# A change to a kernel

A Trainium2 kernel in raw Bass. Each change is traced through the code before it is run; then its result is given, and at the end why.

## The inputs

From the reference program:

~~~python
kernel_name = 'mk_vit_tower_d1_tok_img768_r4_dde462'
~~~

The reference program's inputs, by name, type and shape:

~~~text
x: float32 [2, 3, 64, 64]
L0_tok_ln_gamma: float32 [144]
L0_tok_ln_beta: float32 [144]
L0_tok_W: float32 [144, 192]
L0_tok_b: float32 [192]
L0_attn_W_attn: float32 [192, 576]
L0_attn_b_attn: float32 [576]
L0_attn_W_proj: float32 [192, 192]
L0_attn_b_proj: float32 [192]
L0_ffn_router_w: float32 [192, 4]
L0_ffn_router_b: float32 [4]
L0_ffn_w1: float32 [4, 192, 192]
L0_ffn_b1: float32 [4, 192]
L0_ffn_w2: float32 [4, 192, 192]
L0_ffn_b2: float32 [4, 192]
~~~

## The kernel

This version passes the check below. Parts that the changes do not touch are left out, as marked.

~~~python
import concourse.bass as bass
from concourse import mybir
from contextlib import ExitStack
def vit_tower(nc, x, tok_gamma, tok_beta, tok_w, tok_b, w_attn, b_attn, w_proj, b_proj,
              router_w, router_b, w1, b1, w2, b2, out):
    fp32 = mybir.dt.float32
    fp32r = mybir.dt.float32r
    bf16 = mybir.dt.bfloat16
    ALU = mybir.AluOpType
    ACT = mybir.ActivationFunctionType
    AX = mybir.AxisListType
    P = 128
    B, C, IMG, _ = x.shape
    PATCH = 4
    SHIFT = PATCH // 2
    G = IMG // PATCH
    ROWS = C * PATCH
    KINDS = 3
    FK = ROWS * PATCH
    F = KINDS * FK
    FB = F - P
    D = tok_w.shape[1]
    DB = D - P
    S = G * G
    TPB = S // P
    NT = B * TPB
    TOK = B * S
    H = 12
    HS = D // H
    HG = 4
    NG = H // HG
    UNITS = B * NG
    PAIRS = H // 2
    SLOT = 4 * HS
    NE, HID = router_w.shape[1], w1.shape[2]
    NH = NE * HID
    HC = NH // P
    TOK_EPS = 1e-5
# ... lines 39 to 44 stand in the diff
        def sb(name, shape, dt=fp32):
            return ctx.enter_context(nc.sbuf_tensor(name, shape, dt))
        def sem(name):
            return ctx.enter_context(nc.semaphore(name))
# ... lines 49 to 51 left out
        patches = sb("patches", [B * G, G, F])
        tokens = sb("tokens", [P, NT, F])
        tokw_a = sb("tokw_a", [P, D])
        tokw_b = sb("tokw_b", [FB + 1, D])
        gb_a = sb("gb_a", [P, 2])
# ... lines 57 to 64 stand in the diff
        w1_b = sb("w1_b", [DB + 1, NH])
        w2_sb = sb("w2_sb", [P, HC, D])
        b2_sb = sb("b2_sb", [NE, D])
        ident = sb("ident", [P, P])
        ident_r = sb("ident_r", [P, P], fp32r)
        ident_b = sb("ident_b", [P, P], bf16)
# ... lines 71 to 76 stand in the diff
        mv = sb("mv", [P, NT, 2])
        var_eps = sb("var_eps", [P, NT])
        rstd = sb("rstd", [P, NT])
        xn = sb("xn", [P, NT, D])
        xt_a = sb("xt_a", [P, TOK])
# ... lines 82 to 89 stand in the diff
        v_aug = sb("v_aug", [P, NT, H, 2 * HS])
        neg_max = sb("neg_max", [P, 2, TPB, HG])
# ... lines 92 to 101 stand in the diff
        onehot_t = sb("onehot_t", [NE, TOK])
        others_t = sb("others_t", [NE, TOK], bf16)
        hidden = sb("hidden", [P, B, HC, S])
        skip = sb("skip", [P, NT, D])
# ... lines 106 to 131 stand in the diff
        def small_use(what):
            w = 0 if what in SMALL[0] else 1
            return w, SMALL[w].index(what)
        img_in, up_in, zero_in = sem("img_in"), sem("up_in"), sem("zero_in")
        pad_done = sem("pad_done")
        patches_done = sem("patches_done")
        tokens_in = [sem(f"tokens_in{t}") for t in range(NT)]
        tokw_in, qkvw_in, projw_in, rw_in = sem("tokw_in"), sem("qkvw_in"), sem("projw_in"), sem("rw_in")
        w1_in, w2_in = sem("w1_in"), sem("w2_in")
        consts = sem("consts")
        idents = sem("idents")
        ones_set = sem("ones_set")
        dve_step = sem("dve_step")
        pool_step = sem("pool_step")
# ... lines 146 to 152 stand in the diff
        maxt_done = sem("maxt_done")
        exp_done = sem("exp_done")
# ... lines 155 to 161 stand in the diff
        result_done = sem("result_done")
        out_done = sem("out_done")
# ... lines 164 to 172 stand in the diff
            for b in range(B):
# ... lines 174 to 187 stand in the diff
            sp.wait_ge(out_done, 16 * NT)
        @block.gpsimd
        def _(pool):
            step = [0]
            def link(ins):
                step[0] += 1
                ins.then_inc(pool_step, 1)
                pool.wait_ge(pool_step, step[0])
            link(nc.gpsimd.memset(ident[:], 0.0))
            link(nc.gpsimd.affine_select(out=ident[:], in_=ident[:], compare_op=ALU.not_equal, fill=1.0,
                                         base=0, pattern=[[-1, P]], channel_multiplier=1))
            nc.gpsimd.tensor_copy(ident_b[:], ident[:]).then_inc(idents, 1)
            link(nc.gpsimd.memset(minus_half[:], -0.5))
# ... lines 201 to 206 stand in the diff
            nc.gpsimd.affine_select(out=head_rows[:], in_=head_rows[:], compare_op=ALU.not_equal,
                                    fill=1.0, base=-HG, pattern=[[-1, HG], [0, P]],
                                    channel_multiplier=1).then_inc(consts, 1)
            link(nc.gpsimd.memset(expert_rows[:], 0.0))
            ev = expert_rows[:].rearrange("e (f n) -> e f n", f=NE)
            nc.gpsimd.affine_select(out=ev, in_=ev, compare_op=ALU.not_equal, fill=OFF, base=0,
                                    pattern=[[-1, NE], [0, HID]], channel_multiplier=1).then_inc(consts, 1)
# ... lines 214 to 232 stand in the diff
                pool.wait_ge(var_done, n_rstd[0])
                s = slice(TPB * b, TPB * b + TPB)
                nc.gpsimd.tensor_tensor(rstd[:, s], var_eps[:, s], minus_half[:], ALU.pow).then_inc(rstd_done, 1)
            def causal(u):
                pool.wait_ge(exp_done, u + 1)
                on = probs[:, u % 2, 0:HG * S].rearrange("p (g q) -> p g q", g=HG)[:, :, 0:P]
                off = probs[:, u % 2, HG * S:].rearrange("p (g q) -> p g q", g=HG)
                for blk in (on, off):
# ... lines 241 to 258 stand in the diff
                rows = x[b, :, SHIFT:IMG - SHIFT, :].rearrange("c (i r) w -> i c (r w)", r=PATCH)
                act.dma_start(img_up[B + b:B * G:B, :, :].rearrange("i (c r) w -> i c (r w)", c=C),
                              rows).then_inc(up_in, 16)
            act.dma_start(first_up[:, :, SHIFT:PATCH, :], x[:, :, 0:SHIFT, :]).then_inc(up_in, 16)
# ... lines 263 to 275 stand in the diff
                return w
            def tok_turned(t):
                w = small_in(("tok_t", t))
                nc.scalar.activation(ft_a[:, cols(t)], small[w][:, 0:P], ACT.Identity, bias=gb_a[:, 1:2],
                                     scale=gb_a[:, 0:1]).then_inc(ft_done, 1)
                nc.scalar.activation(ft_b[0:FB, cols(t)], small[w][0:FB, P:2 * P], ACT.Identity,
                                     bias=gb_b[:, 1:2], scale=gb_b[:, 0:1]).then_inc(ft_done, 1)
            def turned_copy(what, dst_a, dst_b, done):
                w = small_in(what)
                t = what[1]
                nc.scalar.activation(dst_a[:, cols(t)], small[w][:, 0:P], ACT.Copy).then_inc(done, 1)
                nc.scalar.activation(dst_b[0:DB, cols(t)], small[w][0:DB, P:2 * P], ACT.Copy).then_inc(done, 1)
            def split_high(t):
                a, n = big_use(("qkv", t))
                act.wait_ge(big_full[a], n + 1)
                if t >= 2:
                    a2, n2 = big_use(("turn", t - 2))
# ... lines 293 to 303 stand in the diff
                act.wait_ge(big_full[a], n + 1)
                nc.scalar.activation(qk_t[:, 0:8, cols(t)],
                                     big[a][:, 0:2 * 512].rearrange("p (n q) -> p n q", n=8),
                                     ACT.Copy).then_inc(turned, 1)
            def max_rows(u):
                w = small_in(("max_t", u))
                if u >= 2:
                    a, n = big_use(("expo", u - 2))
                    act.wait_ge(big_full[a], n + 1)
                src = small[w][0:2 * HG, 0:P].bitcast(bf16)
                nc.scalar.activation(max_t[:, u % 2, :], src, ACT.Copy).then_inc(maxt_done, 1)
            def exps(u):
                a, n = big_use(("expo", u))
                act.wait_ge(big_full[a], n + 1)
                if u >= 2:
                    w, m = small_use(("pv", u - 2))
                    act.wait_ge(small_full[w], m + 1)
                nc.scalar.activation(probs[:, u % 2, :], big[a][:, :], ACT.Exp, scale=SCALE).then_inc(exp_done, 1)
            def gelu(b):
                a, n = big_use(("hidden", b))
# ... lines 324 to 347 stand in the diff
            def link(ins):
                step[0] += 1
                ins.then_inc(dve_step, 1)
                dve.wait_ge(dve_step, step[0])
            def small_in(what):
                w, n = small_use(what)
                dve.wait_ge(small_full[w], n + 1)
                return w
            def big_in(what):
# ... lines 357 to 367 stand in the diff
                return patches[:, j0:G, FK * k:FK * k + FK].rearrange("p j (r c) -> p j r c", c=PATCH)
            dve.wait_ge(img_in, 16 * B)
            nc.vector.tensor_copy(patch_view(0), img[:].rearrange("p r (j c) -> p j r c", c=PATCH))\
                .then_inc(patches_done, 1)
# ... lines 372 to 381 left out
            def normalise(src, b, eps, width):
# ... lines 383 to 389 left out
                for t in ts:
                    last = nc.vector.bn_aggr(mv[:, t, :], stats[:, t, :])
# ... lines 392 to 395 left out
                nc.vector.tensor_scalar(var_eps[:, ts[0]:ts[-1] + 1], mv[:, ts[0]:ts[-1] + 1, 1], eps, None,
                                        ALU.add).then_inc(var_done, 1)
                n_rstd[0] += 1
                dve.wait_ge(rstd_done, n_rstd[0])
                for t in ts:
                    nc.vector.tensor_scalar(xn[:, t, 0:width], src(t), mv[:, t, 0:1], rstd[:, t:t + 1],
# ... lines 402 to 417 stand in the diff
                                      big[a][:, 2 * 512:3 * 512].rearrange("p (n q) -> p n q", n=4))\
                    .then_inc(turned, 1)
            def maxima(u):
                a = big_in(("scores", u))
                if u >= 2:
                    w, n = small_use(("max_t", u - 2))
                    dve.wait_ge(small_full[w], n + 1)
                p = u % 2
                nc.vector.tensor_reduce(neg_max[:, p, 0, :],
                                        big[a][:, 2 * 512:3 * 512].rearrange("p (g k) -> p g k", g=HG),
                                        AX.X, ALU.max, negate=True).then_inc(max_done, 1)
                nc.vector.tensor_reduce(neg_max[:, p, 1, :],
                                        big[a][:, 0:2 * 512].rearrange("p (g k) -> p g k", g=HG),
                                        AX.X, ALU.max, negate=True).then_inc(max_done, 1)
                dve.wait_ge(max_done, 2 * u + 2)
# ... lines 433 to 513 stand in the diff
                }[stage]
            def ready(what):
                w, n = small_use(what)
                if n:
                    pe.wait_ge(*read_by(SMALL[w][n - 1]))
                return w
            def big_ready(what):
                a, n = big_use(what)
                if n:
                    pe.wait_ge(*read_by(BIG[2 * (n - 1) + a]))
                return a
            def mm(o, l, r, start=True, stop=True, **k):
                return nc.tensor.matmul(o, l, r, start=start, stop=stop, **k)
            def turn(what, src, width):
                w = ready(what)
                nc.tensor.transpose(small[w][:, 0:P], src[:, 0:P], ident[:])
                nc.tensor.transpose(small[w][0:width - P, P:2 * P], src[:, P:width], ident[:])\
                    .then_inc(small_full[w], 1)
            def rows_out(what, xa, xb, wa, wb, width):
                w = ready(what)
                t = what[1]
                mm(small[w][:, 0:width], xa[:, cols(t)], wa, stop=False)
                mm(small[w][:, 0:width], xb[:, cols(t)], wb, start=False).then_inc(small_full[w], 1)
            def qkv(t):
                a = big_ready(("qkv", t))
                pe.wait_ge(x2t_done, 2 * t + 2)
                for o, c0, c1 in ((0, 0, 2 * D), (512, 2 * D, 3 * D)):
                    mm(big[a][:, o:o + c1 - c0], xt_a[:, cols(t)], qkvw_a[:, c0:c1], stop=False)
                    last = mm(big[a][:, o:o + c1 - c0], xt_b[:, cols(t)], qkvw_b[:, c0:c1], start=False)
# ... lines 543 to 550 stand in the diff
                        halves[:, t % 2, 2 * n:2 * n + 2, :, :].rearrange("p n s d -> p (n s d)"), ident_r[:])
                last.then_inc(big_full[a], 1)
# ... lines 553 to 555 left out
            def scores(u):
# ... lines 557 to 575 left out
            def max_rows(u):
                w = ready(("max_t", u))
                pe.wait_ge(max_split, u + 1)
                for i in range(TPB):
                    last = nc.tensor.transpose(
                        small[w][0:2 * HG, 64 * i:64 * i + 64].bitcast(bf16),
                        max_parts[:, u % 2, i, :, :].rearrange("p s g -> p (s g)"), ident_b[:])
                last.then_inc(small_full[w], 1)
            def shifted_scores(u):
# ... lines 585 to 595 left out
                for k0, js in ((P, (0, 2)), (0, (0, 2)), (0, (1, 3)), (P, (1, 3))):
                    if (k0, js[0]) == (P, 1):
                        pe.wait_ge(even_shifted, u + 1)
                    for j in js:
                        hd = HG * g + j
                        last = mm(place(j, k0), qk(hd, 1, b, k0, k0 + P), qk(hd, 0, b, k0, S),
                                  start=False, skip_group_check=True)
                    if (k0, js[0]) == (P, 0):
                        last.then_inc(even_shifted, 1)
                last.then_inc(big_full[a], 1)
            def values(u):
# ... lines 607 to 629 stand in the diff
                    mm(o, expert_rows[:, P * c:P * c + P], others_t[:, s], stop=False)
                    mm(o, w1_a[:, P * c:P * c + P], xt_a[:, s], start=False, stop=False)
                    last = mm(o, w1_b[:, P * c:P * c + P], xt_b[:, s], start=False)
                last.then_inc(big_full[a], 1)
            def experts_out(t):
# ... lines 635 to 637 left out
                mm(small[w][:, 0:D], onehot_t[:, cols(t)], b2_sb[:], stop=False)
                for c in range(HC):
# ... lines 640 to 697 stand in the diff
def kernel(**inputs):
    import numpy as _np
# ... lines 700 to 704 left out
    for name in _INS:
        a = _np.ascontiguousarray(inputs[name])
        arrays[f"in_{name}_dram"] = a
        args.append(nc.dram_tensor(f"in_{name}_dram", a.shape, _mybir.dt.from_np(a.dtype), kind="ExternalInput").ap())
# ... lines 709 to 712 left out
~~~

## The check

Each version is built for the chip and then run in the instruction-level simulator with its race detector on. The run must end, and the outputs must be finite and agree with the reference within bounds. A version can fail by a data race, a semaphore race, a deadlock, NaN or inf, wrong values, a read of memory that it has not written, or a refusal by the build. The simulator fills memory that was never written with NaN and refuses most reads of bytes that still belong to an earlier tile. The race detector takes semaphore waits and drains, with what follows from them, as order. Queue order serves between TensorE's matmuls and transposes, except in the row-tile case below; on another engine it does not order a compute instruction's write after an earlier compute instruction's read, whatever the distance. It also counts as data races, when nothing orders them, two engines on one PSUM bank and 32-partition quadrant, reads included; two matmuls from different row tiles of one tiling mode into one bank and quadrant; and two Pool instructions in which different Q7 cores both read or both write the same 16 partitions, the cores being counted from each operand's start partition. A wait on an engine's compute instruction covers its earlier compute instructions. Most reads of SBUF or PSUM bytes last written under another tensor's name are refused, padding included.

## Change 1, to the kernel above

~~~diff
--- before.py
+++ after.py
@@ -39,6 +39,7 @@
     EPS = 1e-5
     SCALE = float(HS) ** -0.5
     MASKED = -1e30
+    WARM = 24
     OFF = float(2 ** 30)
     ctx = ExitStack()
     with ctx:
@@ -57,8 +58,7 @@
         gb_b = sb("gb_b", [FB, 2])
         qkvw_a = sb("qkvw_a", [P, 3 * D])
         qkvw_b = sb("qkvw_b", [DB + 1, 3 * D])
-        projw_a = sb("projw_a", [P, D])
-        projw_b = sb("projw_b", [DB + 1, D])
+        projw = sb("projw", [P, NG, D])
         rw_a = sb("rw_a", [P, NE])
         rw_b = sb("rw_b", [DB + 1, NE])
         w1_a = sb("w1_a", [P, NH])
@@ -71,6 +71,8 @@
         later = sb("later", [P, P], bf16)
         head_rows = sb("head_rows", [2 * HG, HG, P], bf16)
         expert_rows = sb("expert_rows", [NE, NH], bf16)
+        ones = sb("ones", [P, 2 * HS])
+        warm = sb("warm", [P, 512], bf16)
         minus_half = sb("minus_half", [P, TPB])
         first_wins = sb("first_wins", [P, TPB, NE])
         stats = sb("stats", [P, NT, 6])
@@ -82,8 +84,6 @@
         xt_b = sb("xt_b", [DB + 1, TOK])
         ft_a = sb("ft_a", [P, TOK])
         ft_b = sb("ft_b", [FB + 1, TOK])
-        at_a = sb("at_a", [P, TOK])
-        at_b = sb("at_b", [DB + 1, TOK])
         h = sb("h", [P, NT, D])
         halves = sb("halves", [P, 2, 2 * H, 4, HS], fp32r)
         qk_t = sb("qk_t", [P, 2 * PAIRS, TOK], fp32r)
@@ -92,10 +92,8 @@
         max_parts = sb("max_parts", [P, 2, TPB, 2, HG], bf16)
         max_t = sb("max_t", [2 * HG, 2, S], bf16)
         probs = sb("probs", [P, 2, HG * (S + P)])
+        recip = sb("recip", [P, 2, S])
         ctx_t = sb("ctx_t", [P, B, NG, S])
-        recip = sb("recip", [P, NT, H])
-        ctx_n = sb("ctx_n", [P, NT, D])
-        logit = sb("logit", [P, NT, NE])
         best = sb("best", [P, NT])
         tie = sb("tie", [P, NT, NE])
         onehot = sb("onehot", [P, NT, NE])
@@ -106,26 +104,27 @@
         result = sb("result", [P, NT, D])
         big = [ctx.enter_context(nc.psum_tensor(f"big{i}", [P, 3 * 512], fp32)) for i in range(2)]
         small = [ctx.enter_context(nc.psum_tensor(f"small{i}", [P, 512], fp32)) for i in range(2)]
-        BIG = []
+        ORDER = []
         for b in range(B):
-            for t in (TPB * b, TPB * b + 1):
-                BIG += [("qkv", t), ("turn", t)]
-        for i in range(UNITS + 1):
-            BIG += [("scores", i)] * (i < UNITS) + [("expo", i - 1)] * (i >= 1)
-        BIG += [("hidden", b) for b in range(B)]
-        SMALL = [[], []]
-        for b in range(B):
-            for stage in ("tok_t", "tok"):
-                for t in (TPB * b, TPB * b + 1):
-                    SMALL[t % 2].append((stage, t))
-        for t in range(NT):
-            SMALL[t % 2].append(("x2_t", t))
-        for u in range(UNITS):
-            SMALL[0].append(("max_t", u))
-            SMALL[1].append(("pv", u))
-        for stage in ("ctx", "ctx_t", "proj", "x3_t", "route", "onehot_t", "y"):
-            for t in range(NT):
-                SMALL[t % 2].append((stage, t))
+            ORDER += [("tok_t", t) for t in (TPB * b, TPB * b + 1)]
+            ORDER += [("tok", t) for t in (TPB * b, TPB * b + 1)]
+        ORDER += [(stage, t) for stage in ("x2_t", "qkv", "turn") for t in range(TPB)]
+        between = {
+            0: [("x2_t", 2), ("x2_t", 3)],
+            1: [("qkv", 2), ("qkv", 3)],
+            2: [("turn", 2), ("turn", 3)],
+            6: [("proj", 0), ("proj", 1)],
+            7: [("x3_t", 0), ("x3_t", 1), ("route", 0)],
+        }
+        for i in range(UNITS + 3):
+            ORDER += [("scores", i)] * (i < UNITS) + between.get(i, [])
+            ORDER += [("max_t", i - 1)] * (1 <= i <= UNITS) + [("pv", i - 3)] * (i >= 3)
+            ORDER += [("expo", i - 1)] * (1 <= i <= UNITS)
+        ORDER += [("onehot_t", 0), ("proj", 2), ("proj", 3), ("hidden", 0), ("x3_t", 2), ("x3_t", 3),
+                  ("route", 1), ("y", 0), ("y", 1), ("onehot_t", 1), ("hidden", 1), ("y", 2), ("y", 3)]
+        BIG = [use for use in ORDER if use[0] in ("qkv", "turn", "scores", "expo", "hidden")]
+        SMALL = [[use for use in ORDER if use not in BIG and
+                  (use[0] == "pv" if use[0] in ("pv", "max_t") else use[1] % 2) == w] for w in range(2)]
         def big_use(what):
             n = BIG.index(what)
             return n % 2, n // 2
@@ -146,7 +145,7 @@
         var_done = sem("var_done")
         rstd_done = sem("rstd_done")
         xn_done = sem("xn_done")
-        ft_done, x2t_done, ctxt_done, x3t_done = (sem(n) for n in ("ft_done", "x2t_done", "ctxt_done", "x3t_done"))
+        ft_done, x2t_done, x3t_done = sem("ft_done"), sem("x2t_done"), sem("x3t_done")
         hi_done, lo_done = sem("hi_done"), sem("lo_done")
         turned = sem("turned")
         max_split = sem("max_split")
@@ -155,7 +154,6 @@
         causal_done = sem("causal_done")
         pv_out = sem("pv_out")
         even_scores, even_shifted = sem("even_scores"), sem("even_shifted")
-        ctxn_done = sem("ctxn_done")
         onehot_done, onehott_done = sem("onehot_done"), sem("onehott_done")
         hidden_done = sem("hidden_done")
         skip_done = sem("skip_done")
@@ -164,9 +162,14 @@
         big_full = [sem(f"big_full{i}") for i in range(2)]
         small_full = [sem(f"small_full{i}") for i in range(2)]
         h_in, h_out, logit_in, max_done = sem("h_in"), sem("h_out"), sem("logit_in"), sem("max_done")
+        warm_set, recip_done, proj_zero = sem("warm_set"), sem("recip_done"), sem("proj_zero")
         block = ctx.enter_context(nc.Block())
         def cols(t):
             return slice(P * t, P * t + P)
+        def regroup(queue, t):
+            i0 = B * (G // TPB) * (t % TPB) + t // TPB
+            queue.dma_start(tokens[:, t, :],
+                            patches[i0:i0 + B * (G // TPB) - 1:B, :, :]).then_inc(tokens_in[t], 16)
         @block.sync
         def _(sp):
             x_rows = x.rearrange("b c (i r) w -> b i c (r w)", r=PATCH)
@@ -174,14 +177,19 @@
                 sp.dma_start(img[b:B * G:B, :, :].rearrange("i (c r) w -> i c (r w)", c=C),
                              x_rows[b]).then_inc(img_in, 16)
             planes = tok_w.rearrange("(q c) n -> c q n", c=F // 16)
-            for c in range(F // 16):
-                dst = tokw_a[16 * c:16 * c + 16, :] if 16 * c < P else tokw_b[0:FB, :]
-                sp.dma_start(dst, planes[c]).then_inc(tokw_in, 16)
+            sp.dma_start(tokw_a[:], planes[0:P // 16]).then_inc(tokw_in, 16)
+            sp.dma_start(tokw_b[0:FB, :], planes[P // 16:]).then_inc(tokw_in, 16)
             sp.wait_ge(patches_done, 4)
-            for t in range(NT):
-                i0 = B * (G // TPB) * (t % TPB) + t // TPB
-                sp.dma_start(tokens[:, t, :],
-                             patches[i0:i0 + B * (G // TPB) - 1:B, :, :]).then_inc(tokens_in[t], 16)
+            for t in (0, 2):
+                regroup(sp, t)
+            sp.dma_start(qkvw_b[0:DB, :], w_attn[P:D, :]).then_inc(qkvw_in, 16)
+            w1_v = w1.rearrange("e d n -> d e n")
+            sp.dma_start(w1_a[:].rearrange("d (e n) -> d e n", e=NE), w1_v[0:P]).then_inc(w1_in, 16)
+            sp.dma_start(w1_b[0:DB, :].rearrange("d (e n) -> d e n", e=NE), w1_v[P:D]).then_inc(w1_in, 16)
+            sp.dma_start(w1_b[DB:DB + 1, :], b1.rearrange("e (a n) -> a (e n)", a=1)).then_inc(w1_in, 16)
+            sp.dma_start(w2_sb[:], w2.rearrange("e n d -> (e n) d").rearrange("(c p) d -> p c d", p=P))\
+                .then_inc(w2_in, 16)
+            sp.dma_start(b2_sb[:], b2).then_inc(w2_in, 16)
             for t in range(NT):
                 sp.wait_ge(result_done, t + 1)
                 sp.dma_start(out[t // TPB, cols(t % TPB), :], result[:, t, :]).then_inc(out_done, 16)
@@ -201,6 +209,7 @@
             link(nc.gpsimd.memset(later[:], 0.0))
             nc.gpsimd.affine_select(out=later[:], in_=later[:], compare_op=ALU.is_ge, fill=MASKED,
                                     base=0, pattern=[[-1, P]], channel_multiplier=1).then_inc(consts, 1)
+            nc.gpsimd.memset(projw[:], 0.0).then_inc(proj_zero, 1)
             link(nc.gpsimd.memset(head_rows[:], 0.0))
             link(nc.gpsimd.affine_select(out=head_rows[:], in_=head_rows[:], compare_op=ALU.not_equal,
                                          fill=1.0, base=0, pattern=[[-1, HG], [0, P]], channel_multiplier=1))
@@ -214,19 +223,7 @@
             for e in range(NE):
                 link(nc.gpsimd.memset(first_wins[:, :, e:e + 1], float(NE - e)))
             nc.gpsimd.memset(v_aug[:], 1.0).then_inc(consts, 1)
-            pool.dma_start(projw_a[:], w_proj[0:P, :]).then_inc(projw_in, 16)
-            pool.dma_start(projw_b[0:DB, :], w_proj[P:D, :]).then_inc(projw_in, 16)
-            pool.dma_start(projw_b[DB:DB + 1, :], b_proj.rearrange("(a n) -> a n", a=1)).then_inc(projw_in, 16)
-            pool.dma_start(rw_a[:], router_w[0:P, :]).then_inc(rw_in, 16)
-            pool.dma_start(rw_b[0:DB, :], router_w[P:D, :]).then_inc(rw_in, 16)
-            pool.dma_start(rw_b[DB:DB + 1, :], router_b.rearrange("(a n) -> a n", a=1)).then_inc(rw_in, 16)
-            w1_v = w1.rearrange("e d n -> d e n")
-            pool.dma_start(w1_a[:].rearrange("d (e n) -> d e n", e=NE), w1_v[0:P]).then_inc(w1_in, 16)
-            pool.dma_start(w1_b[0:DB, :].rearrange("d (e n) -> d e n", e=NE), w1_v[P:D]).then_inc(w1_in, 16)
-            pool.dma_start(w1_b[DB:DB + 1, :], b1.rearrange("e (a n) -> a (e n)", a=1)).then_inc(w1_in, 16)
-            pool.dma_start(w2_sb[:], w2.rearrange("e n d -> (e n) d").rearrange("(c p) d -> p c d", p=P))\
-                .then_inc(w2_in, 16)
-            pool.dma_start(b2_sb[:], b2).then_inc(w2_in, 16)
+            nc.gpsimd.memset(ones[:], 1.0).then_inc(consts, 1)
             n_rstd = [0]
             def rstds(b):
                 n_rstd[0] += 1
@@ -241,18 +238,28 @@
                     nc.gpsimd.affine_select(out=blk, in_=blk, compare_op=ALU.is_ge, fill=0.0, base=0,
                                             pattern=[[0, HG], [1, P]], channel_multiplier=-1)\
                         .then_inc(causal_done, 1)
+            def skips(b):
+                pool.wait_ge(xn_done, 2 * NT + TPB * b + TPB)
+                s = slice(TPB * b, TPB * b + TPB)
+                nc.gpsimd.tensor_tensor(skip[:, s, :], h[:, s, :], xn[:, s, 0:D], ALU.add)\
+                    .then_inc(skip_done, 1)
             rstds(0)
             rstds(1)
-            rstds(0)
-            rstds(1)
-            for u in range(UNITS):
-                causal(u)
-            rstds(0)
-            rstds(1)
-            for t in range(NT):
-                if t % TPB == 0:
-                    pool.wait_ge(xn_done, 2 * NT + t + TPB)
-                nc.gpsimd.tensor_tensor(skip[:, t, :], h[:, t, :], xn[:, t, :], ALU.add).then_inc(skip_done, 1)
+            pool.wait_ge(proj_zero, 1)
+            heads = w_proj.rearrange("(g j d) n -> j d g n", g=NG, j=HG)
+            for j in range(HG):
+                pool.dma_start(projw[2 * HS * j:2 * HS * j + HS, :, :], heads[j]).then_inc(projw_in, 16)
+            pool.dma_start(projw[HS:HS + 1, 0, :], b_proj.rearrange("(a n) -> a n", a=1)).then_inc(projw_in, 16)
+            pool.dma_start(rw_a[:], router_w[0:P, :]).then_inc(rw_in, 16)
+            pool.dma_start(rw_b[0:DB, :], router_w[P:D, :]).then_inc(rw_in, 16)
+            pool.dma_start(rw_b[DB:DB + 1, :], router_b.rearrange("(a n) -> a n", a=1)).then_inc(rw_in, 16)
+            for stage, n in ORDER:
+                if stage == "expo":
+                    causal(n)
+                if stage in ("tok", "proj") and n % TPB == TPB - 1:
+                    rstds(n // TPB)
+                if stage == "proj" and n % TPB == TPB - 1:
+                    skips(n // TPB)
         @block.scalar
         def _(act):
             for b in range(B):
@@ -263,13 +270,14 @@
             with nc.allow_non_contiguous_dma(reason="two small vectors"):
                 for n, vec in enumerate((tok_gamma, tok_beta)):
                     planes = vec.rearrange("(q c a) -> c q a", c=F // 16, a=1)
-                    for c in range(F // 16):
-                        dst = gb_a[16 * c:16 * c + 16, n:n + 1] if 16 * c < P else gb_b[0:FB, n:n + 1]
-                        act.dma_start(dst, planes[c]).then_inc(tokw_in, 16)
+                    act.dma_start(gb_a[:, n:n + 1], planes[0:P // 16]).then_inc(tokw_in, 16)
+                    act.dma_start(gb_b[0:FB, n:n + 1], planes[P // 16:]).then_inc(tokw_in, 16)
             act.dma_start(tokw_b[FB:FB + 1, :], tok_b.rearrange("(a n) -> a n", a=1)).then_inc(tokw_in, 16)
+            act.dma_start(qkvw_b[DB:DB + 1, :], b_attn.rearrange("(a n) -> a n", a=1)).then_inc(qkvw_in, 16)
+            act.wait_ge(patches_done, 4)
+            for t in (1, 3):
+                regroup(act, t)
             act.dma_start(qkvw_a[:], w_attn[0:P, :]).then_inc(qkvw_in, 16)
-            act.dma_start(qkvw_b[0:DB, :], w_attn[P:D, :]).then_inc(qkvw_in, 16)
-            act.dma_start(qkvw_b[DB:DB + 1, :], b_attn.rearrange("(a n) -> a n", a=1)).then_inc(qkvw_in, 16)
             def small_in(what):
                 w, n = small_use(what)
                 act.wait_ge(small_full[w], n + 1)
@@ -293,11 +301,12 @@
                     act.wait_ge(big_full[a2], n2 + 1)
                 q = big[a][:, 0:D].rearrange("p (n d) -> p n d", n=H)
                 k = big[a][:, D:2 * D].rearrange("p (n d) -> p n d", n=H)
-                for j in range(2):
-                    nc.scalar.activation(halves[:, t % 2, 0:H, j, :], q, ACT.Copy).then_inc(hi_done, 1)
-                    nc.scalar.activation(halves[:, t % 2, H:2 * H, 2 * j, :], k, ACT.Copy).then_inc(hi_done, 1)
+                nc.scalar.activation(halves[:, t % 2, 0:H, 0:2, :], q.unsqueeze(2).to_broadcast([P, H, 2, HS]),
+                                     ACT.Copy).then_inc(hi_done, 1)
+                nc.scalar.activation(halves[:, t % 2, H:2 * H, 0:4:2, :],
+                                     k.unsqueeze(2).to_broadcast([P, H, 2, HS]), ACT.Copy).then_inc(hi_done, 1)
                 v = big[a][:, 512:512 + D].rearrange("p (n d) -> p n d", n=H)
-                act.wait_ge(consts, 4)
+                act.wait_ge(consts, 5)
                 nc.scalar.activation(v_aug[:, t, :, 0:HS], v, ACT.Copy).then_inc(hi_done, 1)
             def turned_halves(t):
                 a, n = big_use(("turn", t))
@@ -324,24 +333,25 @@
                 act.wait_ge(big_full[a], n + 1)
                 nc.scalar.activation(hidden[:, b, :, :], big[a][:, :].rearrange("p (c q) -> p c q", c=HC),
                                      ACT.Gelu).then_inc(hidden_done, 1)
-            act.wait_ge(tokw_in, 16 * (3 * (F // 16) + 1))
-            for t in range(NT):
-                tok_turned(t)
-            act.wait_ge(ones_set, 3)
-            for t in range(NT):
-                turned_copy(("x2_t", t), xt_a, xt_b, x2t_done)
-            for t in range(NT):
-                split_high(t)
-                turned_halves(t)
-            for u in range(UNITS):
-                max_rows(u)
-                exps(u)
-            for t in range(NT):
-                turned_copy(("ctx_t", t), at_a, at_b, ctxt_done)
-            for t in range(NT):
-                turned_copy(("x3_t", t), xt_a, xt_b, x3t_done)
-            for b in range(B):
-                gelu(b)
+            act.wait_ge(tokw_in, 16 * 7)
+            act.wait_ge(ones_set, 2)
+            for stage, n in ORDER:
+                if stage == "tok_t":
+                    tok_turned(n)
+                if stage == "x2_t":
+                    turned_copy(("x2_t", n), xt_a, xt_b, x2t_done)
+                if stage == "qkv":
+                    split_high(n)
+                if stage == "turn":
+                    turned_halves(n)
+                if stage == "max_t":
+                    max_rows(n)
+                if stage == "expo":
+                    exps(n)
+                if stage == "x3_t":
+                    turned_copy(("x3_t", n), xt_a, xt_b, x3t_done)
+                if stage == "hidden":
+                    gelu(n)
         @block.vector
         def _(dve):
             step = [0]
@@ -357,11 +367,11 @@
                 a, n = big_use(what)
                 dve.wait_ge(big_full[a], n + 1)
                 return a
+            nc.vector.memset(warm[:], 0.0).then_inc(warm_set, 1)
             nc.vector.memset(first_up[:, :, 0:SHIFT, :], 0.0).then_inc(zero_in, 1)
             nc.vector.memset(patches[:, 0, 2 * FK:3 * FK], 0.0).then_inc(pad_done, 1)
             nc.vector.memset(ft_b[:], 1.0).then_inc(ones_set, 1)
             nc.vector.memset(xt_b[DB:DB + 1, :], 1.0).then_inc(ones_set, 1)
-            nc.vector.memset(at_b[DB:DB + 1, :], 1.0).then_inc(ones_set, 1)
             dve.wait_ge(idents, 1)
             nc.vector.tensor_copy(ident_r[:], ident[:]).then_inc(idents, 1)
             def patch_view(k, j0=0):
@@ -402,16 +412,15 @@
                                             ALU.subtract, ALU.mult).then_inc(xn_done, 1)
             def split_low(t):
                 a = big_in(("qkv", t))
-                dve.wait_ge(hi_done, 5 * t + 5)
+                dve.wait_ge(hi_done, 3 * t + 3)
                 q = big[a][:, 0:D].rearrange("p (n d) -> p n d", n=H)
                 k = big[a][:, D:2 * D].rearrange("p (n d) -> p n d", n=H)
-                for j in range(2):
-                    nc.vector.tensor_tensor(halves[:, t % 2, 0:H, 2 + j, :], q,
-                                            halves[:, t % 2, 0:H, 0, :].bitcast(fp32), ALU.subtract)\
-                        .then_inc(lo_done, 1)
-                    nc.vector.tensor_tensor(halves[:, t % 2, H:2 * H, 1 + 2 * j, :], k,
-                                            halves[:, t % 2, H:2 * H, 0, :].bitcast(fp32), ALU.subtract)\
-                        .then_inc(lo_done, 1)
+                wide = [P, H, 2, HS]
+                for x_, rows, slots in ((q, slice(0, H), slice(2, 4)), (k, slice(H, 2 * H), slice(1, 4, 2))):
+                    nc.vector.tensor_tensor(
+                        halves[:, t % 2, rows, slots, :], x_.unsqueeze(2).to_broadcast(wide),
+                        halves[:, t % 2, rows, 0, :].bitcast(fp32).unsqueeze(2).to_broadcast(wide),
+                        ALU.subtract).then_inc(lo_done, 1)
             def turned_halves(t):
                 a = big_in(("turn", t))
                 nc.vector.tensor_copy(qk_t[:, 8:2 * PAIRS, cols(t)],
@@ -433,81 +442,76 @@
                 link(nc.vector.tensor_copy(max_parts[:, p, :, 0, :], neg_max[:, p, :, :]))
                 nc.vector.tensor_tensor(max_parts[:, p, :, 1, :], neg_max[:, p, :, :],
                                         max_parts[:, p, :, 0, :], ALU.subtract).then_inc(max_split, 1)
-            def pv_copy(u):
+            def context(u):
                 w = small_in(("pv", u))
-                nc.vector.tensor_copy(ctx_t[:, u // NG, u % NG, :], small[w][:, 0:S]).then_inc(pv_out, 1)
-            def context(t):
-                w = small_in(("ctx", t))
-                acc = small[w][:, 0:NG * P].rearrange("p (n d) -> p n d", n=H)
-                link(nc.vector.reciprocal(recip[:, t, :], acc[:, :, HS]))
-                ins = nc.vector.tensor_tensor(
-                    ctx_n[:, t, :].rearrange("p (n d) -> p n d", n=H), acc[:, :, 0:HS],
-                    recip[:, t, :].unsqueeze(2).to_broadcast([P, H, HS]), ALU.mult)
-                ins.then_inc(ctxn_done, 1)
+                nc.vector.reciprocal(recip[:, u % 2, :], small[w][:, S:2 * S]).then_inc(recip_done, 1)
+                dve.wait_ge(recip_done, u + 1)
+                nc.vector.tensor_tensor(ctx_t[:, u // NG, u % NG, :], small[w][:, 0:S], recip[:, u % 2, :],
+                                        ALU.mult).then_inc(pv_out, 1)
             def attention_out(t):
                 w = small_in(("proj", t))
                 nc.vector.tensor_tensor(h[:, t, :], small[w][:, 0:D], h[:, t, :], ALU.add).then_inc(h_out, 1)
                 dve.wait_ge(h_out, t + 1)
-            def route(t):
-                w = small_in(("route", t))
-                nc.vector.tensor_copy(logit[:, t, :], small[w][:, 0:NE]).then_inc(logit_in, 1)
-                dve.wait_ge(logit_in, t + 1)
-                link(nc.vector.tensor_reduce(best[:, t:t + 1], logit[:, t, :], AX.X, ALU.max))
-                link(nc.vector.scalar_tensor_tensor(out=tie[:, t, :], in0=logit[:, t, :], scalar=best[:, t:t + 1],
-                                                    in1=first_wins[:, 0, :], op0=ALU.is_equal, op1=ALU.mult))
-                link(nc.vector.tensor_reduce(best[:, t:t + 1], tie[:, t, :], AX.X, ALU.max))
-                nc.vector.tensor_scalar(onehot[:, t, :], tie[:, t, :], best[:, t:t + 1], None,
-                                        ALU.is_equal).then_inc(onehot_done, 1)
-            def onehot_rows(t):
-                w = small_in(("onehot_t", t))
-                nc.vector.tensor_copy(onehot_t[:, cols(t)], small[w][0:NE, 0:P]).then_inc(onehott_done, 1)
-                nc.vector.tensor_scalar(others_t[:, cols(t)], small[w][0:NE, 0:P], 1.0, None,
+            def route(b):
+                w = small_in(("route", b))
+                s = slice(TPB * b, TPB * b + TPB)
+                logit = small[w][:, 0:TPB * NE].rearrange("p (t e) -> p t e", t=TPB)
+                top = best[:, s].unsqueeze(2).to_broadcast([P, TPB, NE])
+                link(nc.vector.tensor_reduce(best[:, s], logit, AX.X, ALU.max))
+                nc.vector.tensor_tensor(tie[:, s, :], logit, top, ALU.is_equal).then_inc(logit_in, 1)
+                dve.wait_ge(logit_in, b + 1)
+                link(nc.vector.tensor_tensor(tie[:, s, :], tie[:, s, :], first_wins[:], ALU.mult))
+                link(nc.vector.tensor_reduce(best[:, s], tie[:, s, :], AX.X, ALU.max))
+                nc.vector.tensor_tensor(onehot[:, s, :], tie[:, s, :], top, ALU.is_equal)\
+                    .then_inc(onehot_done, 1)
+            def onehot_rows(b):
+                w = small_in(("onehot_t", b))
+                s = slice(S * b, S * b + S)
+                nc.vector.tensor_scalar(others_t[:, s], small[w][0:NE, 0:S], 1.0, None,
                                         ALU.subtract).then_inc(onehott_done, 1)
+                nc.vector.tensor_copy(onehot_t[:, s], small[w][0:NE, 0:S]).then_inc(onehott_done, 1)
             def last_sum(t):
                 w = small_in(("y", t))
-                dve.wait_ge(skip_done, t + 1)
+                dve.wait_ge(skip_done, t // TPB + 1)
                 nc.vector.tensor_tensor(result[:, t, :], small[w][:, 0:D], skip[:, t, :],
                                         ALU.add).then_inc(result_done, 1)
             for b in range(B):
                 for t in (TPB * b, TPB * b + 1):
                     dve.wait_ge(tokens_in[t], 16)
                 normalise(lambda t: tokens[:, t, :], b, TOK_EPS, F)
-            for b in range(B):
-                for t in (TPB * b, TPB * b + 1):
-                    w = small_in(("tok", t))
-                    nc.vector.tensor_copy(h[:, t, :], small[w][:, 0:D]).then_inc(h_in, 1)
-                    dve.wait_ge(h_in, t + 1)
-                normalise(lambda t: h[:, t, :], b, EPS, D)
-            for t in range(NT):
-                split_low(t)
-                turned_halves(t)
-            for i in range(UNITS + 2):
-                if i < UNITS:
-                    maxima(i)
-                if i >= 2:
-                    pv_copy(i - 2)
-            for t in range(NT):
-                context(t)
-            for b in range(B):
-                for t in (TPB * b, TPB * b + 1):
-                    attention_out(t)
-                normalise(lambda t: h[:, t, :], b, EPS, D)
-            for t in range(NT):
-                route(t)
-            for t in range(NT):
-                onehot_rows(t)
-            for t in range(NT):
-                last_sum(t)
+            for stage, n in ORDER:
+                if stage == "tok":
+                    w = small_in(("tok", n))
+                    nc.vector.tensor_copy(h[:, n, :], small[w][:, 0:D]).then_inc(h_in, 1)
+                    dve.wait_ge(h_in, n + 1)
+                if stage == "proj":
+                    attention_out(n)
+                if stage in ("tok", "proj") and n % TPB == TPB - 1:
+                    normalise(lambda t: h[:, t, :], n // TPB, EPS, D)
+                if stage == "qkv":
+                    split_low(n)
+                if stage == "turn":
+                    turned_halves(n)
+                if stage == "scores":
+                    maxima(n)
+                if stage == "pv":
+                    context(n)
+                if stage == "route":
+                    route(n)
+                if stage == "onehot_t":
+                    onehot_rows(n)
+                if stage == "y":
+                    last_sum(n)
         @block.tensor
         def _(pe):
             def read_by(what):
                 stage, n = what
                 return {
                     "tok_t": (ft_done, 2 * n + 2), "tok": (h_in, n + 1), "x2_t": (x2t_done, 2 * n + 2),
-                    "qkv": (lo_done, 4 * n + 4), "turn": (turned, 2 * n + 2),
+                    "qkv": (lo_done, 2 * n + 2), "turn": (turned, 2 * n + 2),
                     "scores": (max_done, 2 * n + 2), "max_t": (maxt_done, n + 1),
                     "expo": (exp_done, n + 1), "pv": (pv_out, n + 1),
-                    "ctx": (ctxn_done, n + 1), "ctx_t": (ctxt_done, 2 * n + 2), "proj": (h_out, n + 1),
+                    "proj": (h_out, n + 1),
                     "x3_t": (x3t_done, 2 * n + 2), "route": (logit_in, n + 1),
                     "onehot_t": (onehott_done, 2 * n + 2), "hidden": (hidden_done, n + 1),
                     "y": (result_done, n + 1),
@@ -543,8 +547,8 @@
                 last.then_inc(big_full[a], 1)
             def turn_halves(t):
                 a = big_ready(("turn", t))
-                pe.wait_ge(lo_done, 4 * t + 4)
-                pe.wait_ge(hi_done, 5 * t + 5)
+                pe.wait_ge(lo_done, 2 * t + 2)
+                pe.wait_ge(hi_done, 3 * t + 3)
                 for n in range(2 * PAIRS):
                     last = nc.tensor.transpose(
                         big[a][:, P * n:P * n + P].bitcast(fp32r),
@@ -607,23 +611,26 @@
                 w = ready(("pv", u))
                 b, g = u // NG, u % NG
                 pe.wait_ge(causal_done, 2 * u + 2)
-                for k, (o, q0) in enumerate(((0, 0), (HG * S, P))):
-                    for j in range(HG):
-                        n = 2 * (j % 2) + j // 2
-                        pr = probs[:, u % 2, o + (S - q0) * n:o + (S - q0) * (n + 1)]
-                        last = mm(small[w][32 * j:32 * j + 32, q0:S], v_aug[:, TPB * b + k, HG * g + j, :], pr,
-                                  start=(k == 0), stop=(k == 1), skip_group_check=True)
+                for of_ones in (0, 1):
+                    for k, (o, q0) in enumerate(((0, 0), (HG * S, P))):
+                        for j in range(HG):
+                            n = 2 * (j % 2) + j // 2
+                            pr = probs[:, u % 2, o + (S - q0) * n:o + (S - q0) * (n + 1)]
+                            v = ones[:] if of_ones else v_aug[:, TPB * b + k, HG * g + j, :]
+                            last = mm(small[w][32 * j:32 * j + 32, S * of_ones + q0:S * of_ones + S], v, pr,
+                                      start=(k == 0), stop=(k == 1), skip_group_check=True)
                 last.then_inc(small_full[w], 1)
-            def context_rows(t):
-                w = ready(("ctx", t))
+            def project(t):
+                w = ready(("proj", t))
                 b = t // TPB
                 pe.wait_ge(pv_out, NG * (b + 1))
                 for g in range(NG):
-                    last = nc.tensor.transpose(small[w][:, P * g:P * g + P], ctx_t[:, b, g, cols(t % TPB)], ident[:])
+                    last = mm(small[w][:, 0:D], ctx_t[:, b, g, cols(t % TPB)], projw[:, g, :], start=(g == 0),
+                              stop=(g == NG - 1))
                 last.then_inc(small_full[w], 1)
             def hidden_in(b):
                 a = big_ready(("hidden", b))
-                pe.wait_ge(onehott_done, 2 * TPB * (b + 1))
+                pe.wait_ge(onehott_done, 2 * b + 2)
                 s = slice(S * b, S * b + S)
                 for c in range(HC):
                     o = big[a][:, S * c:S * c + S]
@@ -640,58 +647,64 @@
                     last = mm(small[w][:, 0:D], hidden[:, b, c, cols(t % TPB)], w2_sb[:, c, :],
                               start=False, stop=(c == HC - 1))
                 last.then_inc(small_full[w], 1)
+            pe.wait_ge(warm_set, 1)
+            for i in range(WARM):
+                mm(big[1][:, 0:512], warm[:, 0:P], warm[:])
             pe.wait_ge(idents, 2)
-            pe.wait_ge(consts, 4)
-            pe.wait_ge(ones_set, 3)
-            for b in range(B):
-                for t in (TPB * b, TPB * b + 1):
-                    pe.wait_ge(xn_done, t + 1)
-                    turn(("tok_t", t), xn[:, t, :], F)
-                for t in (TPB * b, TPB * b + 1):
-                    pe.wait_ge(ft_done, 2 * t + 2)
-                    rows_out(("tok", t), ft_a, ft_b, tokw_a[:], tokw_b[:], D)
-            for t in range(NT):
-                pe.wait_ge(xn_done, NT + t + 1)
-                turn(("x2_t", t), xn[:, t, :], D)
-            pe.wait_ge(qkvw_in, 16 * 3)
-            for t in range(NT):
-                qkv(t)
-                turn_halves(t)
-            pe.wait_ge(turned, 2 * NT)
-            for i in range(UNITS + 2):
-                if i < UNITS:
-                    scores(i)
-                if 1 <= i <= UNITS:
-                    max_rows(i - 1)
-                    shifted_scores(i - 1)
-                if i >= 2:
-                    values(i - 2)
-            for t in range(NT):
-                context_rows(t)
-            for t in range(NT):
-                pe.wait_ge(ctxn_done, t + 1)
-                turn(("ctx_t", t), ctx_n[:, t, :], D)
-            pe.wait_ge(projw_in, 16 * 3)
-            for t in range(NT):
-                pe.wait_ge(ctxt_done, 2 * t + 2)
-                rows_out(("proj", t), at_a, at_b, projw_a[:], projw_b[:], D)
-            for t in range(NT):
-                pe.wait_ge(xn_done, 2 * NT + t + 1)
-                turn(("x3_t", t), xn[:, t, :], D)
-            pe.wait_ge(rw_in, 16 * 3)
-            for t in range(NT):
-                pe.wait_ge(x3t_done, 2 * t + 2)
-                rows_out(("route", t), xt_a, xt_b, rw_a[:], rw_b[:], NE)
-            for t in range(NT):
-                w = ready(("onehot_t", t))
-                pe.wait_ge(onehot_done, t + 1)
-                nc.tensor.transpose(small[w][0:NE, 0:P], onehot[:, t, :], ident[:]).then_inc(small_full[w], 1)
-            pe.wait_ge(w1_in, 16 * 3)
-            for b in range(B):
-                hidden_in(b)
-            pe.wait_ge(w2_in, 16 * 2)
-            for t in range(NT):
-                experts_out(t)
+            pe.wait_ge(ones_set, 2)
+            for stage, n in ORDER:
+                if stage == "tok_t":
+                    pe.wait_ge(xn_done, n + 1)
+                    turn(("tok_t", n), xn[:, n, :], F)
+                if stage == "tok":
+                    pe.wait_ge(ft_done, 2 * n + 2)
+                    rows_out(("tok", n), ft_a, ft_b, tokw_a[:], tokw_b[:], D)
+                if stage == "x2_t":
+                    pe.wait_ge(xn_done, NT + n + 1)
+                    turn(("x2_t", n), xn[:, n, :], D)
+                if stage == "qkv":
+                    pe.wait_ge(qkvw_in, 16 * 3)
+                    qkv(n)
+                if stage == "turn":
+                    turn_halves(n)
+                if stage == "scores":
+                    pe.wait_ge(consts, 5)
+                    pe.wait_ge(turned, 2 * TPB * (n // NG + 1))
+                    scores(n)
+                if stage == "max_t":
+                    max_rows(n)
+                if stage == "expo":
+                    shifted_scores(n)
+                if stage == "pv":
+                    values(n)
+                if stage == "proj":
+                    pe.wait_ge(projw_in, 16 * (HG + 1))
+                    project(n)
+                if stage == "x3_t":
+                    pe.wait_ge(xn_done, 2 * NT + n + 1)
+                    turn(("x3_t", n), xn[:, n, :], D)
+                if stage == "route":
+                    pe.wait_ge(rw_in, 16 * 3)
+                    w = ready(("route", n))
+                    pe.wait_ge(x3t_done, 2 * TPB * (n + 1))
+                    for i in range(TPB):
+                        o, c = small[w][:, NE * i:NE * i + NE], cols(TPB * n + i)
+                        mm(o, xt_a[:, c], rw_a[:], stop=False)
+                        last = mm(o, xt_b[:, c], rw_b[:], start=False)
+                    last.then_inc(small_full[w], 1)
+                if stage == "onehot_t":
+                    w = ready(("onehot_t", n))
+                    pe.wait_ge(onehot_done, n + 1)
+                    for i in range(TPB):
+                        last = nc.tensor.transpose(small[w][0:NE, P * i:P * i + P], onehot[:, TPB * n + i, :],
+                                                   ident[:])
+                    last.then_inc(small_full[w], 1)
+                if stage == "hidden":
+                    pe.wait_ge(w1_in, 16 * 3)
+                    hidden_in(n)
+                if stage == "y":
+                    pe.wait_ge(w2_in, 16 * 2)
+                    experts_out(n)
 _INS = ['x', 'L0_tok_ln_gamma', 'L0_tok_ln_beta', 'L0_tok_W', 'L0_tok_b', 'L0_attn_W_attn', 'L0_attn_b_attn',
         'L0_attn_W_proj', 'L0_attn_b_proj', 'L0_ffn_router_w', 'L0_ffn_router_b', 'L0_ffn_w1', 'L0_ffn_b1',
         'L0_ffn_w2', 'L0_ffn_b2']
~~~

### Trace

1. Hunks in order.
- WARM is added.
- `projw [P,NG,D]` replaces `projw_a/_b`. `ones` and `warm` are added. `at_*`, `ctx_n` and `logit` go, and `recip` becomes `[P,2,S]`.
- One `ORDER` list replaces the BIG and SMALL construction.
- Semaphores `warm_set`, `recip_done` and `proj_zero` are added; `ctxt_done` and `ctxn_done` go.
- Loads are merged and moved between the SP, ACT and Pool queues.
- `skips(b)` is added. ACT, DVE, Pool and PE all walk `ORDER`.
- `split_high` and `split_low` use broadcasts, with `hi_done` at 3 per tile and `lo_done` at 2.
- `context` divides directly, `route` and `onehot_rows` work per batch, `values` adds a ones pass, and `project` contracts `ctx_t` with `projw`.

2. Sizes. `small` holds 512 columns and now takes `S:2*S`, so S=256, TPB=2 and G=16. FK=48 with C=3, so F=144 and FB=16. With B=2, NT=4, NG=3 and UNITS=6. The `SLOT = 4*HS` layout and 24 half-slots agree with D=192, HS=16.

3. Load counts.
- `tokw_in`: SP gives 2, ACT gives 4+1, total 7, and ACT waits `16 * 7`.
- `qkvw_in`: SP 1, ACT 2, total 3.
- `projw_in`: HG+1=5. `rw_in` 3, `w1_in` 3, `w2_in` 2. All are waits on the full total.
- `consts`: later, head_rows, expert_rows, v_aug, ones, giving 5. `ones_set`: ft_b and xt_b, giving 2.

4. Does `[P,D]` against `planes[0:P // 16]`, shape [8,16,192], load legally and in order? The retained regroup copy already pairs `tokens[:, t, :]` [128,144] with [8,16,144]. Destination row 16c+q receives source row 9q+c, as the removed loop did. It closes.

5. `projw`. The memset increments `proj_zero`, and Pool waits for it before issuing the loads. `heads[j]` is [16,3,192] into partitions 32j..32j+15. Rows 32j+16..31 of `ctx_t` hold sum × reciprocal, about 1. Only row 16 of g=0 carries `b_proj`; the other rows are zero. The bias enters once.

6. `values`. For quadrant j, pass 0 writes columns 0..255 with start and adds 128..255. Pass 1 then starts at 256..511. The Trainium skill's PSUM page says `first_mm` clears written bits and not data, over bank × quadrant. The first group is finished by then, so its values survive. Each `ones` start is followed by its own k=1 addition at 384..511.

7. DVE `context`: `dve.wait_ge(recip_done, u + 1)` orders the reciprocal before its use. Slot reuse at u+2 follows a PE wait on `pv_out`. Each instruction has one PSUM input. `route` keeps logits in PSUM once per instruction, and `logit_in` comes after the last such read.

8. Warm matmuls: `warm_set` covers the operand. They write one bank of big1, and later PE writes follow in queue order. No reader touches that result.

9. BIG by index, with buffer = index % 2: 0 qkv0, 1 qkv1, 2 turn0, 3 turn1, 4 scores0, 5 scores1, 6 qkv2, 7 qkv3, 8 expo0, 9 scores2, 10 turn2, 11 turn3, 12 expo1, 13 scores3, 14 expo2, 15 scores4, 16 expo3, 17 scores5, 18 expo4, 19 expo5, 20 hidden0, 21 hidden1.

10. qkv reuse: turn0 waits `lo_done` 2. DVE's `split_low` first waits `hi_done, 3 * t + 3`, including ACT's v copy. So both readers are covered for turn0 and turn1, and likewise for qkv2 and qkv3.

11. Is `turned` still a sound counter? Each turn t gets one increment from ACT (0:8) and one from DVE (8:2*PAIRS). `read_by` gives `"turn": (turned, 2 * n + 2)`. Formerly qkv and turn alternated, so turn(t+1) reused turn(t)'s buffer and itself waited for both readers. Now turn0 and turn1 sit in different buffers, and turn1 waits only for qkv1's reader. ACT may increment for both before DVE does for either.

12. First trips: before `scores(0)` PE executes `pe.wait_ge(turned, 2 * TPB * (n // NG + 1))`, value 4. Only turn0 and turn1 have been issued, so all four increments are required. The later wait for 2 inside `big_ready` is then harmless. scores1 also needs 4.

13. Middle trip, i=2. PE issues scores2, turn2, turn3, max_t1, expo1. Waits for turn2: `exp_done` 1. For turn3: scores2 gives `max_done` 6, plus `lo_done` 8 and `hi_done` 12. None covers DVE's turned_halves(2), which comes after maxima(2) on DVE.

14. expo1, index 12, reuses big0 after BIG[10]=turn2. `big_ready` waits `turned >= 6`. Base is 4. Pending increments are ACT turn2, DVE turn2, ACT turn3 and DVE turn3. Six can be ACT2+DVE2, or ACT2+ACT3. ACT's turned_halves(3) waits only for its own `big_full`, so both sets are possible.

15. Does another wait force DVE turn2 first? PE `max_rows(1)` waits `max_split` 2, from DVE maxima(1), earlier than turn2. Its small0 predecessor is max_t0, giving `maxt_done` 1 from ACT. `even_shifted` is PE's own. The head of `shifted_scores` is left out, but DVE's increments after maxima(2) up to and including turn2's reader consist of `turned` alone in its printed walk. An ACT `maxt_done` would only prove that ACT2 and ACT3 happened, leaving the wrong pair sufficient. At the wait for 6 PE knows only the base of 4, so that wait is ambiguous.

16. Consequence: PE may write expo1 into bank 2 of big0 while DVE still reads turn2's `2 * 512:3 * 512`, a data race behind the same wait. Even if DVE happens to be early, the value 6 does not identify which increments met it.

17. Later places: scores3 waits `turned` 8, the full count. `exps(u)` waits for pv(u-2), issued before expo(u). proj0 waits `pv_out` 3, with pv0..2 already earlier in `ORDER`. `xn_done` reaches 10 for `skips(0)` and 12 for `skips(1)`. All engines follow one order, so no cycle appears.

18. Ranking: the ambiguous `turned >= 6` wait at expo1 exists on every schedule. The bank overlap depends on DVE being late. Nothing earlier fails. The forecast is a semaphore race on `turned`, with a PSUM data race as the next candidate.

Verdict before the run: it fails with a semaphore race (chance of passing: 6 in 100).

### Result

The version failed with a semaphore race.

~~~text
SemaphoreRace: DVE (I-395) increments semaphore 128:turned from 6 to 7 and is not ordered after PE (I-748)'s wait for it >= 6, which can be met by Activation (I-230) (incremented it to 5) and also by this update: on hardware the wait may pass after either.
~~~

## Trying a fix

Steps 13 to 15 found it: PE (I-748) is expo1's wait `turned >= 6`, Activation (I-230) brings 5, and DVE (I-395) brings 7 unordered. Tiles 2 and 3 share one count, so 6 names no set of readers; here each buffer gets its own.

~~~diff
--- before.py
+++ after.py
@@ -148,5 +148,5 @@
         ft_done, x2t_done, x3t_done = sem("ft_done"), sem("x2t_done"), sem("x3t_done")
         hi_done, lo_done = sem("hi_done"), sem("lo_done")
-        turned = sem("turned")
+        turned = [sem(f"turned{i}") for i in range(2)]
         max_split = sem("max_split")
         maxt_done = sem("maxt_done")
@@ -314,5 +314,5 @@
                 nc.scalar.activation(qk_t[:, 0:8, cols(t)],
                                      big[a][:, 0:2 * 512].rearrange("p (n q) -> p n q", n=8),
-                                     ACT.Copy).then_inc(turned, 1)
+                                     ACT.Copy).then_inc(turned[t % 2], 1)
             def max_rows(u):
                 w = small_in(("max_t", u))
@@ -426,5 +426,5 @@
                 nc.vector.tensor_copy(qk_t[:, 8:2 * PAIRS, cols(t)],
                                       big[a][:, 2 * 512:3 * 512].rearrange("p (n q) -> p n q", n=4))\
-                    .then_inc(turned, 1)
+                    .then_inc(turned[t % 2], 1)
             def maxima(u):
                 a = big_in(("scores", u))
@@ -509,5 +509,5 @@
                 return {
                     "tok_t": (ft_done, 2 * n + 2), "tok": (h_in, n + 1), "x2_t": (x2t_done, 2 * n + 2),
-                    "qkv": (lo_done, 2 * n + 2), "turn": (turned, 2 * n + 2),
+                    "qkv": (lo_done, 2 * n + 2), "turn": (turned[n % 2], 2 * (n // 2) + 2),
                     "scores": (max_done, 2 * n + 2), "max_t": (maxt_done, n + 1),
                     "expo": (exp_done, n + 1), "pv": (pv_out, n + 1),
@@ -670,5 +670,6 @@
                 if stage == "scores":
                     pe.wait_ge(consts, 5)
-                    pe.wait_ge(turned, 2 * TPB * (n // NG + 1))
+                    for one in turned:
+                        pe.wait_ge(one, TPB * (n // NG + 1))
                     scores(n)
                 if stage == "max_t":
~~~

Turn 0 and turn 2 count on `turned[0]`, turn 1 and turn 3 on `turned[1]`. expo1 then waits for 4, which needs both readers of turn 2. Waits for 2 precede PE's next turn on that buffer, so no later increment can race. `scores` waits on both semaphores. The other counters each have one incrementing engine or a full total at the printed waits. The risk is a second fault or a use of `turned` in a left-out line. Chance of passing: 85 in 100.

The patched version passed the check.

The run confirms that the message is gone and no second fault shows; the patched version was not run on a chip. The patch cures the fault: each wait now needs both readers of every tile counted so far on its semaphore. It gives up no safe overlap. The forecast's "one incrementing engine or a full total" is false for `idents`: Pool and DVE raise it, and `dve.wait_ge(idents, 1)` is partial, though safe, since DVE's increment follows that wait.

## Why change 1 failed

The deciding rule concerns a wait for at least a count. An increment that the wait did not count is safe when it is ordered after the wait, or after the increments counted; here neither held. The message shows the rule at work. The first kernel put every turn in big1, so turn t+1 waited for both readers of turn t.

A chip can be harmed (not run): the wait may pass with DVE's read of big0's third bank outstanding. The Trainium skill's PSUM page says that a TensorE write colliding there raises an error and that the colliding read mostly gets wrong data.

The trace in hindsight. The forecast was right. Step 14 decided it, though its list of pairs omits DVE for tiles 2 and 3.

Step 15 holds. The printed `maxt_done` wait for 1 is met by Activation's `max_rows(0)`, which precedes turn 2 in `ORDER` and says nothing of tiles 2 and 3. Its remark on what a `maxt_done` "would only prove" concerns a possible wait in the left-out head of `shifted_scores`: a count of 2 would follow Activation's copies of tiles 2 and 3, and not DVE's.

Step 16 assumes expo 1's writes to the third bank, whose start is left out; `exps` reads all of `big[a]`, so it is likely. The patched version excludes that overlap too, since `turned[0]` reaches 4 only after DVE's read of turn 2. The message settles the semaphore race, not the PSUM overlap.

To carry over. When a change reorders buffer reuse, recheck each semaphore that more than one engine or DMA increments: a partial count is sound only if the increments meant are the only ones that can have reached it. Here alternating uses had guaranteed that, and the new order did not.
